# A change to a kernel

A Trainium2 kernel in raw Bass. Each change is traced through the code before it is run; then its result is given, and at the end why.

## The inputs

From the reference program:

~~~python
kernel_name = 'mk_vit_tower_d1_tok_img1024_r4_3a5fec'
~~~

The reference program's inputs, by name, type and shape:

~~~text
x: float32 [32, 3, 96, 96]
L0_tok_W_lin: float32 [256, 768]
L0_tok_b_lin: float32 [256]
L0_tok_class_token: float32 [1, 1, 256]
L0_tok_position_embeddings: float32 [1, 37, 256]
L0_attn_Wq: float32 [256, 256]
L0_attn_Wk: float32 [256, 256]
L0_attn_Wv: float32 [256, 256]
L0_attn_Wc: float32 [256, 256]
L0_ffn_w1: float32 [1024, 256]
L0_ffn_conv_w: float32 [1024, 1, 3]
L0_ffn_conv_b: float32 [1024]
L0_ffn_w2: float32 [256, 1024]
~~~

## The kernel

This version passes the check below. Parts that the changes do not touch are left out, as marked.

~~~python
import concourse.bass as bass
from concourse import mybir
from contextlib import ExitStack
def vit_tower(nc: bass.Bass, x, w_lin, b_lin, cls, pos, wq, wk, wv, wc, w1, conv_w, conv_b, w2, out):
    fp32 = mybir.dt.float32
    fp32r = mybir.dt.float32r
    bf16 = mybir.dt.bfloat16
    ALU = mybir.AluOpType
    ACT = mybir.ActivationFunctionType
    AX = mybir.AxisListType
    P = 128
    B, C, H, W = x.shape
    D, F = w_lin.shape
    HID = w1.shape[0]
    PS = 16
    HP, WP = H // PS, W // PS
    L = HP * WP + 1
    KF = F // P
    KD = D // P
    KH = HID // P
    HB = 16
    NHALF = B // HB
    TI = P // L
    SIZES = [9, 9, 9, 5]
    assert sum(SIZES) == B
    G = len(SIZES)
    FIRST = [sum(SIZES[:g]) for g in range(G)]
    T = [n * L for n in SIZES]
    TILES = [[(i * L, min(TI, n - i) * L) for i in range(0, n, TI)] for n in SIZES]
    NT = [len(tiles) for tiles in TILES]
    DONE = [sum(NT[:g]) for g in range(G + 1)]
    TM, NTM = max(T), max(NT)
    R = TI * L
    EPS_LN, EPS_K, EPS_Q = 1e-5, 1e-6, 1e-5
    ROUND = 1.5 * 2.0 ** 23
    QMAX = 127.0
    BANK = 512
    NPAIR = 4
    BY_POOL = (1, 3)
    def tiles(name, g):
        return [(name + "01", g)] + [(name + "2", g)] * (NT[g] > 2)
    def step_uses(g):
        f, e = g - 1, g - 2
        up, down, nxt = f >= 0, e >= 0, g + 1 < G
        use = [("v", g)] + (tiles("f2_", g - 3) if g >= 3 else []) + [("q", g)]
        use += [("emb01", g + 1)] * (nxt and g > 0) + [("xqT", f)] * up + [("w2T",)] * (g == 1)
        use += [("scale", e)] * down + [("x", 1, k) for k in range(KF)] * (g == 0)
        use += [("emb2", g + 1)] * (nxt and NT[min(g + 1, G - 1)] > 2)
        use += [("f1", f, i) for i in range(KH // 2 - 1)] * up + tiles("wc", g)
        use += [("w1T",)] * (g == 0) + [("f1", f, KH // 2 - 1)] * up + (tiles("f2_", e) if g == G - 1 else [])
        return use + [("hnT", g + 1), ("k", g + 1)] * nxt
    ring = [("lin", 0), ("lin", 1)] + [("x", 0, k) for k in range(KF)]
    ring += tiles("emb", 0) + [("wsum",), ("emb01", 1), ("hnT", 0), ("k", 0)]
    ring += [u for g in range(G) for u in step_uses(g)]
    ring += [("xqT", G - 1)] + [("f1", G - 1, i) for i in range(KH // 2)]
    ring += [("scale", G - 2), ("scale", G - 1)] + tiles("f2_", G - 2) + tiles("f2_", G - 1)
    pair_of = {key: n % NPAIR for n, key in enumerate(ring)}
    before = {key: ring[n - NPAIR] for n, key in enumerate(ring) if n >= NPAIR}
    with ExitStack() as ctx:
        def sb(name, shape, dt=fp32):
            return ctx.enter_context(nc.sbuf_tensor(name, shape, dt))
        def channels(name, k, dt=fp32, at=None):
            flat = sb(name, [P, k * TM], dt)[:, :] if at is None else at.bitcast(dt)
            return lambda g: flat[:, :k * T[g]].rearrange("p (k t) -> p k t", k=k)
        def sem(name):
            return ctx.enter_context(nc.semaphore(name))
        x_flat = sb("x_flat", [P, C * PS * W])
        x_sb = x_flat[:HB * HP, :].rearrange("p (c m) -> p c m", c=C)
        x_r = sb("x_r", [HB * HP, C, WP, PS * PS])
        lin_sb = sb("lin_sb", [P, KD, F])
        linT = sb("linT", [P, KF, D])
        wq_sb, wk_sb, wv_sb, wc_sb = (sb(n, [P, KD, D]) for n in ("wq_sb", "wk_sb", "wv_sb", "wc_sb"))
        w1q = sb("w1q", [P, KH, D], bf16)
        w2q = sb("w2q", [P, KD, HID], bf16)
        w1T = sb("w1T", [P, KD, KH, P], fp32r)
        w2T = sb("w2T", [P, KH, D], bf16)
        cw_sb = sb("cw_sb", [P, KH, 3])
        cb_sb = sb("cb_sb", [P, KH])
        pos_sb = sb("pos_sb", [R, D])
        add_sb = sb("add_sb", [R, D])
        ident = sb("ident", [P, P])
        ident_b = sb("ident_b", [P, P], bf16)
        ones = sb("ones", [P, P])
        image_start = sb("image_start", [P, KD * TM])
        minus_half = sb("minus_half", [P, NTM])
        round_sb = sb("round_sb", [P, 1])
        warm = sb("warm", [P, 1])
        wabs = sb("wabs", [P, 2])
        wmean = sb("wmean", [P, 2])
        wscale = sb("wscale", [P, 2])
        wstep = sb("wstep", [P, 2])
        xT = sb("xT", [P, KF, B * L])
        h1 = sb("h1", [R, 2, NTM, D])
        h2_all = sb("h2", [P, 3, NTM, D])
        h2 = h2_all[:R]
        o_sb = sb("o_sb", [R, 2, NTM, D])
        stats = sb("stats", [R, NTM, 6])
        mv = sb("mv", [R, NTM, 2])
        var1 = sb("var1", [R, NTM])
        nmean1 = sb("nmean1", [R, NTM])
        rstd1 = sb("rstd1", [R, NTM])
        hn = sb("hn", [R, NTM, D])
        hnT = channels("hnT", KD)
        k_sb = channels("k_sb", KD)
        kv_sb = channels("kv_sb", KD)
        ksum = channels("ksum", KD)
        kvsum = channels("kvsum", KD)
        krec = channels("krec", KD)
        mix = channels("mix", KD, fp32, x_flat[:, :KD * TM])
        tq = channels("tq", KD)
        o_t = channels("o_t", KD, fp32, x_flat[:, KD * TM:2 * KD * TM])
        stats2 = sb("stats2", [R, NTM, 6])
        mv2 = sb("mv2", [R, NTM, 2])
        var2 = sb("var2", [R, NTM])
        nmean2 = sb("nmean2", [R, NTM])
        rstd2 = sb("rstd2", [R, NTM])
        cen = sb("cen", [R, NTM, D])
        cmax = sb("cmax", [R, NTM])
        amax1 = sb("amax1", [R, NTM])
        step1 = sb("step1", [R, NTM])
        inv1 = sb("inv1", [R, NTM])
        fac1 = sb("fac1", [R, NTM])
        qr = sb("qr", [R, NTM, D])
        xq = sb("xq", [R, NTM, D])
        even = [t + t % 2 for t in T]
        xq_parts = [sb(name, [P, KD * max(even)], fp32r) for name in ("xq_hi", "xq_lo")]
        hi_padded, lo_padded = (
            lambda g, flat=flat: flat[:, :KD * even[g]].rearrange("p (k t) -> p k t", k=KD) for flat in xq_parts)
        xq_hi, xq_lo = (lambda g, part=part: part(g)[:, :, :T[g]] for part in (hi_padded, lo_padded))
        y_flat = sb("y", [P, KH * TM])
        y = channels("y", KH, fp32, y_flat[:, :])
        act_h = channels("act_h", KH, fp32, x_flat[:, 2 * KD * TM:(2 * KD + KH) * TM])
        hmax = sb("hmax", [P, TM])
        hmax_a = kv_sb(G - 1)[:, 0, :]
        amax2 = sb("amax2", [R, NTM])
        amc2 = sb("amc2", [R, NTM])
        inv2 = sb("inv2", [R, NTM])
        step2 = sb("step2", [R, 2, NTM])
        s_rep = sb("s_rep", [R, NTM, P])
        s_row = sb("s_row", [P, TM])
        z_flat = sb("z", [P, KH * TM])
        z = channels("z", KH, fp32, z_flat[:, :])
        w1_sb = z_flat[:, :KH * D]
        w2_sb = y_flat[:, :KD * HID]
        q2 = channels("q2", KH, bf16)
        spare = xT[:, :, :].rearrange("p k t -> p (k t)")
        last = [spare[:, i * KH * TM:(i + 1) * KH * TM] for i in range(2)] + [spare[:, 2 * KH * TM:2 * KH * TM + KH * TM // 2]]
        act_of, z_of, q2_of = ([buf(g) for g in range(G - 1)] + [channels("", KH, dt, at)(G - 1)] for buf, dt, at in (
            (act_h, fp32, last[0]), (z, fp32, last[1]), (q2, bf16, last[2])))
        pairs = [ctx.enter_context(nc.psum_tensor(f"pair{i}", [P, 2, BANK], fp32)) for i in range(NPAIR)]
        def pair(key):
            return pairs[pair_of[key]]
        x_in = [[sem(f"x_in{h}_{c}") for c in range(C)] for h in range(NHALF)]
        lin_in, attn_w_in, wc_in, w1_in, w2_in, conv_in = (sem(n) for n in (
            "lin_in", "attn_w_in", "wc_in", "w1_in", "w2_in", "conv_in"))
        pos_in, bias_in, cls_in, stored = sem("pos_in"), sem("bias_in"), sem("cls_in"), [sem("stored0"), sem("stored1")]
        ident_z, ident_ok, identb_ok, ones_ok, start_z, start_ok, xT_zero, small_ok, pos_ok = (sem(n) for n in (
            "ident_z", "ident_ok", "identb_ok", "ones_ok", "start_z", "start_ok", "xT_zero", "small_ok", "pos_ok"))
        lin_ps, lin_ok, wabs_ok, wsum_ps, wmean_d, wscale_ok = (sem(n) for n in (
            "lin_ps", "lin_ok", "wabs_ok", "wsum_ps", "wmean_d", "wscale_ok"))
        w1r_d, w2r_d, w1q_ok, w2q_ok, w1T_ps, w1T_ok, w2T_ps, w2T_ok = (sem(n) for n in (
            "w1r_d", "w2r_d", "w1q_ok", "w2q_ok", "w1T_ps", "w1T_ok", "w2T_ps", "w2T_ok"))
        x_ps, emb_ps, hnT_ps, k_ps, v_ps, q_ps, wc_ps, xqT_ps, f1_ps, max_ps, row_ps, f2_ps = (sem(n) for n in (
            "x_ps", "emb_ps", "hnT_ps", "k_ps", "v_ps", "q_ps", "wc_ps", "xqT_ps", "f1_ps", "max_ps", "row_ps",
            "f2_ps"))
        patches_ok, xT_ok, h1_ok, st1_ok, mv1_ok, var1_ok, rstd1_ok, hn_ok, hnT_ok = (sem(n) for n in (
            "patches_ok", "xT_ok", "h1_ok", "st1_ok", "mv1_ok", "var1_ok", "rstd1_ok", "hn_ok", "hnT_ok"))
        k_ok, kv_ok, keps_ok, ksum_ok, kvsum_ok, krec_ok, mix_ok, tq_ok, o_ok = (sem(n) for n in (
            "k_ok", "kv_ok", "keps_ok", "ksum_ok", "kvsum_ok", "krec_ok", "mix_ok", "tq_ok", "o_ok"))
        h2_ok, st2_ok, mv2_ok, var2_ok, rstd2_ok, cen_ok, cmax_ok, am1_ok, amc1_ok, inv1_ok, fac1_ok = (
            sem(n) for n in ("h2_ok", "st2_ok", "mv2_ok", "var2_ok", "rstd2_ok", "cen_ok", "cmax_ok", "am1_ok",
                             "amc1_ok", "inv1_ok", "fac1_ok"))
        qr_ok, xq_ok, hi_ok, lo_ok = (sem(n) for n in ("qr_ok", "xq_ok", "hi_ok", "lo_ok"))
        tap1_ok, tap0_ok, conv_ok, silu_ok, hmax_ok, am2_ok, amc2_ok, inv2_ok, step2_ok, rep_ok, row_ok = (
            sem(n) for n in ("tap1_ok", "tap0_ok", "conv_ok", "silu_ok", "hmax_ok", "am2_ok", "amc2_ok", "inv2_ok",
                             "step2_ok", "rep_ok", "row_ok"))
        z_ok, q2_ok, out_ok, mv_init = sem("z_ok"), sem("q2_ok"), sem("out_ok"), sem("mv_init")
        tap2_ok, tap2_added, zv_ok, regrouped, gate_ok, hmaxh_ok, down_ok, last_ok = (
            sem(n) for n in (
            "tap2_ok", "tap2_added", "zv_ok", "regrouped", "gate_ok", "hmaxh_ok", "down_ok", "last_ok"))
        def emptied(key):
            what, n = key[0], (key[1] if len(key) > 1 else 0)
            two, all_ = DONE[n] + min(2, NT[n]), DONE[n + 1]
            return {
                "lin": (lin_ok, n + 1), "x": (xT_ok, n * KF + key[-1] + 1 if what == "x" else 0),
                "emb01": (h1_ok, two), "emb2": (h1_ok, all_), "hnT": (hnT_ok, n + 1),
                "k": (k_ok, n + 1), "v": (kv_ok, n + 1), "q": (tq_ok, n + 1),
                "wc01": (h2_ok, two), "wc2": (h2_ok, all_), "xqT": (lo_ok, n + 1),
                "wsum": (wmean_d, 1), "w1T": (w1T_ok, 1), "w2T": (w2T_ok, 1),
                "f1": (conv_ok, n * (KH // 2) + key[-1] + 1 if what == "f1" else 0), "scale": (row_ok, n + 1),
                "f2_01": (down_ok, two), "f2_2": (down_ok, all_),
            }[what]
        def by_pool(f, i):
            return i in BY_POOL and (f, i) < (G - 2, KH // 2 - 1)
        def own_taps(f, i):
            return 2 * sum(not by_pool(a, b) for a in range(f + 1) for b in range(KH // 2) if (a, b) < (f, i))
        def by_dve(f):
            return KH // 4 if f == G - 1 else 0
        x_v = x.rearrange("b c (hp p) w -> c b hp (p w)", p=PS)
        xT_v = xT[:, :, :].rearrange("p k (b l) -> p k b l", l=L)
        out_v = out.rearrange("b l d -> (b l) d")
        block = ctx.enter_context(nc.Block())
        @block.sync
        def _(sp):
            def load_x(half):
                for c in range(C):
                    if half >= 1:
                        sp.wait_ge(patches_ok, (half - 1) * C + c + 1)
                    sp.dma_start(x_sb[:, c, :], x_v[c, half * HB:(half + 1) * HB]).then_inc(x_in[half][c], 16)
            sp.dma_start(lin_sb[:, :, :], w_lin.rearrange("(k p) f -> p k f", p=P)).then_inc(lin_in, 16)
            load_x(0)
            for w_sb, w in ((wk_sb, wk), (wv_sb, wv), (wq_sb, wq)):
                sp.dma_start(w_sb[:, :, :], w.rearrange("(k p) e -> p k e", p=P)).then_inc(attn_w_in, 16)
            for i in range(TI):
                sp.dma_start(pos_sb[i * L:(i + 1) * L, :], pos[0]).then_inc(pos_in, 16)
                sp.dma_start(add_sb[i * L + 1:(i + 1) * L, :],
                             b_lin.unsqueeze(0).to_broadcast([L - 1, D])).then_inc(bias_in, 16)
            sp.dma_start(add_sb[0:(TI - 1) * L + 1:L, :], cls[0].to_broadcast([TI, D])).then_inc(cls_in, 16)
            sp.dma_start(w1_sb[:, :], w1.rearrange("(p j) d -> p (j d)", j=KH)).then_inc(w1_in, 16)
            sp.dma_start(w2_sb[:, :].rearrange("p (k h) -> p k h", k=KD),
                         w2.rearrange("(k p) h -> p k h", p=P)).then_inc(w2_in, 16)
            sp.dma_start(wc_sb[:, :, :], wc.rearrange("(k p) e -> p k e", p=P)).then_inc(wc_in, 16)
            sp.dma_start(cw_sb[:, :, :], conv_w.rearrange("(p j) o k -> p j (o k)", j=KH)).then_inc(conv_in, 16)
            sp.dma_start(cb_sb[:, :], conv_b.rearrange("(p j) -> p j", j=KH)).then_inc(conv_in, 16)
            load_x(1)
            for f in range(G):
                start = FIRST[f] * L
                for j, (t0, n) in enumerate(TILES[f]):
                    if f < G - 1:
                        sp.wait_ge(out_ok, DONE[f] + j + 1)
                    else:
                        sp.wait_ge(last_ok, j + 1)
                    sp.dma_start(out_v[start + t0:start + t0 + n, :], o_sb[:n, f % 2, j, :]).then_inc(stored[f % 2], 16)
            for par in range(2):
                sp.wait_ge(stored[par], 16 * sum(NT[par::2]))
        @block.gpsimd
        def _(pool):
            nc.gpsimd.memset(ident[:, :], 0.0).then_inc(ident_z, 1)
            pool.wait_ge(ident_z, 1)
            nc.gpsimd.affine_select(out=ident[:, :], in_=ident[:, :], compare_op=ALU.not_equal, fill=1.0, base=0,
                                    pattern=[[-1, P]], channel_multiplier=1).then_inc(ident_ok, 1)
            nc.gpsimd.memset(xT_v[:, :, :, 0], 0.0).then_inc(xT_zero, 1)
            pool.wait_ge(ident_ok, 1)
            nc.gpsimd.tensor_copy(ident_b[:, :], ident[:, :]).then_inc(identb_ok, 1)
            nc.gpsimd.memset(ones[:, :], 1.0).then_inc(ones_ok, 1)
            nc.gpsimd.memset(round_sb[:, :], ROUND)
            nc.gpsimd.memset(minus_half[:, :], -0.5).then_inc(small_ok, 1)
            nc.gpsimd.memset(image_start[:, :], 1.0).then_inc(start_z, 1)
            pool.wait_ge(start_z, 1)
            nc.gpsimd.memset(image_start[:, :].rearrange("p (i l) -> p i l", l=L)[:, :, 0], 0.0).then_inc(start_ok, 1)
            pool.wait_ge(pos_in, 16 * TI)
            pool.wait_ge(bias_in, 16 * TI)
            pool.wait_ge(cls_in, 16)
            nc.gpsimd.tensor_tensor(pos_sb[:, :], pos_sb[:, :], add_sb[:, :], ALU.add).then_inc(pos_ok, 1)
            def inv_root(var, rstd, var_ok, rstd_ok, g):
                pool.wait_ge(var_ok, g + 1)
                nc.gpsimd.tensor_tensor(rstd[:, :], var[:, :], minus_half[:R, :], ALU.pow).then_inc(rstd_ok, 1)
            def regroup(half):
                for c in range(C):
                    pool.wait_ge(x_in[half][c], 16)
                    pool.wait_ge(x_ps, (half - 1) * KF + (c + 1) * KF // C)
                    nc.gpsimd.tensor_scalar(x_r[:, c, :, :].rearrange("r w (p q) -> r w p q", q=PS),
                                            x_sb[:, c, :].rearrange("r (p w q) -> r w p q", p=PS, q=PS), 1.0, 1.0,
                                            ALU.mult, ALU.mult).then_inc(regrouped, 1)
            def normalise(g):
                if g >= 1:
                    pool.wait_ge(hnT_ps, g)
                pool.wait_ge(rstd1_ok, g + 1)
                for j, (t0, n) in enumerate(TILES[g]):
                    nc.gpsimd.tensor_scalar(hn[:n, j, :], h1[:n, g % 2, j, :], nmean1[:n, j:j + 1],
                                            rstd1[:n, j:j + 1], ALU.add, ALU.mult).then_inc(hn_ok, 1)
            def centre(g):
                if g >= 1:
                    pool.wait_ge(qr_ok, DONE[g])
                pool.wait_ge(var2_ok, g + 1)
                for j, (t0, n) in enumerate(TILES[g]):
                    nc.gpsimd.tensor_scalar(cen[:n, j, :], h2[:n, g % 3, j, :], nmean2[:n, j:j + 1], 1.0, ALU.add,
                                            ALU.mult).then_inc(cen_ok, 1)
            def gate(g):
                pool.wait_ge(tq_ok, g + 1)
                nc.gpsimd.tensor_scalar(tq(g), tq(g), 1.0, 1.0, ALU.add, ALU.mult).then_inc(gate_ok, 1)
                pool.wait_ge(gate_ok, g + 1)
                pool.wait_ge(kvsum_ok, g + 1)
                if g >= 1:
                    pool.wait_ge(o_ok, g)
                nc.gpsimd.tensor_tensor(mix(g), kvsum(g), tq(g), ALU.mult).then_inc(mix_ok, 1)
            def round_tokens(g):
                if g >= 1:
                    pool.wait_ge(xqT_ps, g)
                pool.wait_ge(fac1_ok, g + 1)
                for j, (t0, n) in enumerate(TILES[g]):
                    pool.wait_ge(qr_ok, DONE[g] + j + 1)
                    nc.gpsimd.tensor_scalar(xq[:n, j, :], qr[:n, j, :], -ROUND, step1[:n, j:j + 1], ALU.add,
                                            ALU.mult).then_inc(xq_ok, 1)
            def add_last_tap(f, i):
                pool.wait_ge(conv_ok, f * (KH // 2) + i + 1)
                yv, uv = (t[:, 2 * i:2 * i + 2, :].rearrange("p k (i l) -> p k i l", l=L)[:, :, :, :L - 1]
                          for t in (y(f), act_of[f]))
                nc.gpsimd.tensor_tensor(yv, yv, uv, ALU.add).then_inc(tap2_added, 1)
            def add_residual(f):
                for j, (t0, n) in enumerate(TILES[f]):
                    pool.wait_ge(down_ok, DONE[f] + j + 1)
                    nc.gpsimd.tensor_tensor(o_sb[:n, f % 2, j, :], o_sb[:n, f % 2, j, :], h2[:n, f % 3, j, :],
                                            ALU.add).then_inc(out_ok, 1)
            def scale_hidden(f):
                pool.wait_ge(row_ok, f + 1)
                for i in range(by_dve(f), KH // 2):
                    if 1 <= f < G - 1:
                        pool.wait_ge(q2_ok, KH // 2 * (f - 1) + i + 1)
                    nc.gpsimd.tensor_tensor(z_of[f][:, 2 * i:2 * i + 2, :], act_of[f][:, 2 * i:2 * i + 2, :],
                                            s_row[:, :T[f]].unsqueeze(1).to_broadcast([P, 2, T[f]]),
                                            ALU.mult).then_inc(z_ok, 1)
            pool.wait_ge(small_ok, 1)
            inv_root(var1, rstd1, var1_ok, rstd1_ok, 0)
            normalise(0)
            pool.wait_ge(wscale_ok, 1)
            for n, (w_sb, w_in, r_d) in enumerate(((w1_sb, w1_in, w1r_d), (w2_sb, w2_in, w2r_d))):
                pool.wait_ge(w_in, 16)
                nc.gpsimd.tensor_scalar(w_sb[:, :], w_sb[:, :], wscale[:, n:n + 1], ROUND, ALU.mult,
                                        ALU.add).then_inc(r_d, 1)
                pool.wait_ge(r_d, 1)
                nc.gpsimd.tensor_scalar(w_sb[:, :], w_sb[:, :], -ROUND, 1.0, ALU.add, ALU.mult).then_inc(r_d, 1)
            regroup(1)
            for g in range(G):
                f, e = g - 1, g - 2
                if f >= 0:
                    round_tokens(f)
                gate(g)
                if e >= 0:
                    scale_hidden(e)
                if g + 1 < G:
                    inv_root(var1, rstd1, var1_ok, rstd1_ok, g + 1)
                    normalise(g + 1)
                if g < G - 1:
                    if f >= 0:
                        for i in BY_POOL:
                            add_last_tap(f, i)
                    centre(g)
                    inv_root(var2, rstd2, var2_ok, rstd2_ok, g)
                    if e >= 0:
                        add_residual(e)
            add_last_tap(G - 2, BY_POOL[0])
            centre(G - 1)
            inv_root(var2, rstd2, var2_ok, rstd2_ok, G - 1)
            round_tokens(G - 1)
# ... lines 346 to 350 left out
        def _(pe):
            def take(key):
                if key in before:
                    pe.wait_ge(*emptied(before[key]))
                return pair(key)
            def transpose_lin():
                pe.wait_ge(ident_ok, 1)
                pe.wait_ge(lin_in, 16)
                for n in range(2):
                    ps = take(("lin", n))
                    for k in range(4 * n, min(4 * n + 4, KF)):
                        for d in range(KD):
                            at = (k % 2) * D + d * P
                            last = nc.tensor.transpose(ps[:, (k % 4) // 2, at:at + P], lin_sb[:, d, k * P:(k + 1) * P],
                                                       ident[:, :])
                    last.then_inc(lin_ps, 1)
            def transpose_x(half):
                for k in range(KF):
                    c, f0 = k // 2, (k % 2) * P
                    pe.wait_ge(regrouped if half else patches_ok, c + 1)
                    ps = take(("x", half, k))
                    n = HB * HP
                    for wp in range(WP):
                        at = (wp % 3) * n
                        last = nc.tensor.transpose(ps[:, wp // 3, at:at + n], x_r[:, c, wp, f0:f0 + P], ident[:n, :n])
                    last.then_inc(x_ps, 1)
            def embed(g, j):
                t0, n = TILES[g][j]
                pe.wait_ge(xT_ok, KF * ((FIRST[g] + (t0 + n) // L - 1) // HB + 1))
                ps = take(("emb01" if j == 0 else "emb2", g)) if j != 1 else pair(("emb01", g))
                for k in range(KF):
                    last = nc.tensor.matmul(ps[:n, j % 2, :D], xT[:, k, FIRST[g] * L + t0:FIRST[g] * L + t0 + n], linT[:, k, :],
                                            start=(k == 0), stop=(k == KF - 1))
                last.then_inc(emb_ps, 1)
            def to_channels(g, key, src, src_ok, signal):
                ps = take((key, g))
                for j, (t0, n) in enumerate(TILES[g]):
                    pe.wait_ge(src_ok, DONE[g] + j + 1)
                    for d in range(KD):
                        last = nc.tensor.transpose(ps[:, d, t0:t0 + n], src[:n, j, d * P:(d + 1) * P], ident[:n, :n])
                last.then_inc(signal, 1)
            def project(g, key, w_sb, signal):
                ps = take((key, g))
                pe.wait_ge(hnT_ok, g + 1)
                for e in range(KD):
                    for d in range(KD):
                        last = nc.tensor.matmul(ps[:, e, :T[g]], w_sb[:, d, e * P:(e + 1) * P], hnT(g)[:, d, :],
                                                start=(d == 0), stop=(d == KD - 1))
                last.then_inc(signal, 1)
            def attn_out(g):
                pe.wait_ge(o_ok, g + 1)
                for j, (t0, n) in enumerate(TILES[g]):
                    if j != 1:
                        ps = take(("wc01" if j == 0 else "wc2", g))
                    for d in range(KD):
                        last = nc.tensor.matmul(ps[:n, j % 2, :D], o_t(g)[:, d, t0:t0 + n], wc_sb[:, d, :],
                                                start=(d == 0), stop=(d == KD - 1))
                    last.then_inc(wc_ps, 1)
# ... lines 409 to 421 left out
            def ffn_max(f):
                pe.wait_ge(hmax_ok, f + 1)
                ps = take(("scale", f))
                for j, (t0, n) in enumerate(TILES[f]):
                    last = nc.tensor.transpose(ps[:n, 0, j * P:(j + 1) * P], hmax[:, t0:t0 + n], ident[:, :])
                last.then_inc(max_ps, 1)
            def ffn_row(f):
                pe.wait_ge(rep_ok, f + 1)
                ps = pair(("scale", f))
                for j, (t0, n) in enumerate(TILES[f]):
                    last = nc.tensor.transpose(ps[:, 1, t0:t0 + n], s_rep[:n, j, :], ident[:n, :n])
                last.then_inc(row_ps, 1)
            def ffn_down(f):
                pe.wait_ge(w2T_ok, 1)
                ps = take(("f2_01", f))
                banks = [ps[:, 0], ps[:, 1]] + ([take(("f2_2", f))[:, 0]] if NT[f] > 2 else [])
                for k in range(KH):
                    pe.wait_ge(q2_ok, KH // 2 * f + k // 2 + 1)
                    for ps, (t0, n) in zip(banks, TILES[f]):
                        last = nc.tensor.matmul(ps[:n, :D], q2_of[f][:, k, t0:t0 + n], w2T[:, k, :],
                                                start=(k == 0), stop=(k == KH - 1))
                        if k == KH - 1:
                            last.then_inc(f2_ps, 1)
            def weight_sum():
                pe.wait_ge(wabs_ok, 2)
                pe.wait_ge(ones_ok, 1)
                ps = take(("wsum",))
                nc.tensor.matmul(ps[:, 0, 0:2], ones[:, :], wabs[:, :], start=True, stop=True).then_inc(wsum_ps, 1)
            def transpose_up_weights():
                pe.wait_ge(identb_ok, 1)
                pe.wait_ge(w1q_ok, 1)
                ps = take(("w1T",))[:, :, :].bitcast(bf16)
                for d in range(KD):
                    for k in range(KH):
                        last = nc.tensor.transpose(ps[:, d, k * P:(k + 1) * P], w1q[:, k, d * P:(d + 1) * P],
                                                   ident_b[:, :])
                last.then_inc(w1T_ps, 1)
            def transpose_down_weights():
                pe.wait_ge(w2q_ok, 1)
                ps = take(("w2T",))[:, :, :].bitcast(bf16)
                w2v = w2q[:, :, :].rearrange("p d (c k) -> p d k c", k=KH)
                for k in range(KH):
                    for d in range(KD):
                        at = (k % 4) * D + d * P
                        last = nc.tensor.transpose(ps[:, k // 4, at:at + P], w2v[:, d, k, :], ident_b[:, :])
                last.then_inc(w2T_ps, 1)
            transpose_lin()
# ... lines 469 to 535 left out
            def collect_x(half):
                for k in range(KF):
                    act.wait_ge(x_ps, half * KF + k + 1)
                    n = HB * HP
                    for b in range(2):
                        dst = xT_v[:, k, half * HB:(half + 1) * HB, 1:].rearrange("p b (hp wp) -> p wp b hp", wp=WP)
                        last = nc.scalar.copy(dst[:, 3 * b:3 * b + 3],
                                              pair(("x", half, k))[:, b, :3 * n].rearrange(
                                                  "p (w b h) -> p w b h", w=3, b=HB))
                    last.then_inc(xT_ok, 1)
            def evacuate(key, ps_ready, count, dst, done):
                act.wait_ge(ps_ready, count)
                nc.scalar.copy(dst, pair(key)[:, :, :T[key[1]]]).then_inc(done, 1)
            def keys_exp(g):
                act.wait_ge(k_ps, g + 1)
                if g >= 1:
                    act.wait_ge(ksum_ok, g)
                nc.scalar.activation(k_sb(g), pair(("k", g))[:, :, :T[g]], ACT.Exp).then_inc(k_ok, 1)
            def query_tanh(g):
                act.wait_ge(q_ps, g + 1)
                if g >= 1:
                    act.wait_ge(o_ok, g)
                nc.scalar.activation(tq(g), pair(("q", g))[:, :, :T[g]], ACT.Tanh, scale=0.5).then_inc(tq_ok, 1)
            def scale_tokens(g):
                act.wait_ge(fac1_ok, g + 1)
                if g >= 1:
                    act.wait_ge(xq_ok, DONE[g])
                for j, (t0, n) in enumerate(TILES[g]):
                    nc.scalar.activation(qr[:n, j, :], cen[:n, j, :], ACT.Identity, bias=round_sb[:n, :],
                                         scale=fac1[:n, j:j + 1]).then_inc(qr_ok, 1)
# ... lines 566 to 582 left out
            def silu(f, i):
                act.wait_ge(conv_ok, f * (KH // 2) + i + 1)
                if by_pool(f, i):
                    act.wait_ge(tap2_added, f * len(BY_POOL) + BY_POOL.index(i) + 1)
                if 1 <= f < G - 1:
                    act.wait_ge(z_ok, (f - 1) * (KH // 2) + i + 1)
                    act.wait_ge(hmax_ok, f)
                nc.scalar.activation(act_of[f][:, 2 * i:2 * i + 2, :], y(f)[:, 2 * i:2 * i + 2, :],
                                     ACT.Silu).then_inc(silu_ok, 1)
            def scale_down(f):
                act.wait_ge(step2_ok, f + 1)
                for j, (t0, n) in enumerate(TILES[f]):
                    act.wait_ge(f2_ps, DONE[f] + j + 1)
                    if f >= 2:
                        act.wait_ge(stored[f % 2], 16 * sum(NT[f % 2:f:2]))
                    ps = pair(("f2_01" if j < 2 else "f2_2", f))
                    nc.scalar.activation(o_sb[:n, f % 2, j, :], ps[:n, j % 2, :D], ACT.Copy,
                                         scale=step2[:n, f % 2, j:j + 1]).then_inc(down_ok, 1)
            def scale_row(f):
                act.wait_ge(inv2_ok, f + 1)
                nc.scalar.copy(s_rep[:, :, :], inv2[:, :].unsqueeze(2).to_broadcast([R, NTM, P])).then_inc(rep_ok, 1)
                act.wait_ge(row_ps, f + 1)
                if f >= 1:
                    act.wait_ge(z_ok, f * (KH // 2))
                nc.scalar.copy(s_row[:, :T[f]], pair(("scale", f))[:, 1, :T[f]]).then_inc(row_ok, 1)
            def weight_sums():
                magnitudes = h2_all[:, :, :, :].rearrange("p a b d -> p (a b d)")[:, :KH * D]
                for n, (w_sb, w_in) in enumerate(((w1_sb, w1_in), (w2_sb, w2_in))):
                    act.wait_ge(w_in, 16)
                    if n >= 1:
                        act.wait_ge(wabs_ok, n)
                    nc.scalar.activation(magnitudes, w_sb[:, :], ACT.Abs, accum_out=wabs[:, n:n + 1]).then_inc(wabs_ok, 1)
            def collect_hi(g):
                act.wait_ge(xqT_ps, g + 1)
                if g >= 1:
                    act.wait_ge(f1_ps, g * (KH // 2))
                nc.scalar.copy(xq_hi(g), pair(("xqT", g))[:, :, :T[g]]).then_inc(hi_ok, 1)
# ... lines 620 to 622 left out
            def keys(g):
                if g >= 1:
                    act.wait_ge(q_ps, g)
                evacuate(("hnT", g), hnT_ps, g + 1, hnT(g), hnT_ok)
                if g == 1:
                    act.wait_ge(w1T_ps, 1)
                    nc.scalar.copy(w1T[:, :, :, :].rearrange("p d k c -> p d (k c)"),
                                   pair(("w1T",))[:, :, :].bitcast(bf16)).then_inc(w1T_ok, 1)
                keys_exp(g)
# ... lines 632 to 675 left out
        def _(dve):
            def regroup(half):
                for c in range(C):
                    dve.wait_ge(x_in[half][c], 16)
                    nc.vector.tensor_copy(x_r[:, c, :, :].rearrange("r w (p q) -> r w p q", q=PS),
                                          x_sb[:, c, :].rearrange("r (p w q) -> r w p q", p=PS, q=PS)).then_inc(
                                              patches_ok, 1)
            def embed_add(g, j):
                    t0, n = TILES[g][j]
                    if g >= 2:
                        dve.wait_ge(h2_ok, DONE[g - 1])
                    dve.wait_ge(emb_ps, DONE[g] + j + 1)
                    ps = pair(("emb01" if j < 2 else "emb2", g))
                    nc.vector.tensor_tensor(h1[:n, g % 2, j, :], ps[:n, j % 2, :D], pos_sb[:n, :], ALU.add).then_inc(h1_ok, 1)
            def moments(g, src, src_ok, st, mvv, nmean, var, st_ok, mv_ok, var_ok):
                for j, (t0, n) in enumerate(TILES[g]):
                    if src is h1 and g == 0:
                        continue
                    dve.wait_ge(src_ok, DONE[g] + j + 1)
                    nc.vector.bn_stats(st[:n, j, :], src[:n, g % src.shape[1], j, :]).then_inc(st_ok, 1)
                for j, (t0, n) in enumerate(TILES[g]):
                    dve.wait_ge(st_ok, DONE[g] + j + 1)
                    nc.vector.bn_aggr(mvv[:n, j, :], st[:n, j, :]).then_inc(mv_ok, 1)
                dve.wait_ge(mv_ok, DONE[g + 1])
                nc.vector.tensor_scalar(nmean[:, :], mvv[:, :, 0], -1.0, None, ALU.mult)
                nc.vector.tensor_scalar(var[:, :], mvv[:, :, 1], EPS_LN, None, ALU.add).then_inc(var_ok, 1)
            def key_values(g):
                dve.wait_ge(v_ps, g + 1)
                dve.wait_ge(k_ok, g + 1)
                nc.vector.tensor_tensor(kv_sb(g), pair(("v", g))[:, :, :T[g]], k_sb(g), ALU.mult).then_inc(kv_ok, 1)
                first = k_sb(g).rearrange("p d (i l) -> p d i l", l=L)[:, :, :, 0]
                dve.wait_ge(kv_ok, g + 1)
                nc.vector.tensor_scalar(first, first, EPS_K, None, ALU.add).then_inc(keps_ok, 1)
            def running_sums(g):
                dve.wait_ge(start_ok, 1)
                dve.wait_ge(keps_ok, g + 1)
                nc.vector.tensor_tensor_scan(ksum(g).rearrange("p d t -> p (d t)"), image_start[:, :KD * T[g]],
                                             k_sb(g).rearrange("p d t -> p (d t)"), 0.0, ALU.mult,
                                             ALU.add).then_inc(ksum_ok, 1)
                nc.vector.tensor_tensor_scan(kvsum(g).rearrange("p d t -> p (d t)"), image_start[:, :KD * T[g]],
                                             kv_sb(g).rearrange("p d t -> p (d t)"), 0.0, ALU.mult,
                                             ALU.add).then_inc(kvsum_ok, 1)
            def keys_reciprocal(g, d):
                dve.wait_ge(ksum_ok, g + 1)
                nc.vector.reciprocal(krec(g)[:, d, :], ksum(g)[:, d, :]).then_inc(krec_ok, 1)
            def running_mean(g):
                dve.wait_ge(krec_ok, KD * (g + 1))
                dve.wait_ge(mix_ok, g + 1)
                if g >= 1:
                    dve.wait_ge(wc_ps, DONE[g])
                nc.vector.tensor_tensor(o_t(g), mix(g), krec(g), ALU.mult).then_inc(o_ok, 1)
            def residual(g):
                if g >= 3:
                    dve.wait_ge(out_ok, DONE[g - 2])
                for j, (t0, n) in enumerate(TILES[g]):
                    dve.wait_ge(wc_ps, DONE[g] + j + 1)
                    ps = pair(("wc01" if j < 2 else "wc2", g))
                    nc.vector.scalar_tensor_tensor(h2[:n, g % 3, j, :], ps[:n, j % 2, :D], 0.5, h1[:n, g % 2, j, :], ALU.mult,
                                                   ALU.add).then_inc(h2_ok, 1)
            def token_scales(g):
# ... lines 736 to 749 left out
                nc.vector.tensor_tensor(fac1[:, :], inv1[:, :], rstd2[:, :], ALU.mult)
                nc.vector.tensor_scalar(step1[:, :], step1[:, :], wmean[:R, 0:1], None, ALU.mult).then_inc(fac1_ok, 1)
            def collect_lo(g):
                dve.wait_ge(hi_ok, g + 1)
                nc.vector.tensor_tensor(xq_lo(g), pair(("xqT", g))[:, :, :T[g]], xq_hi(g).bitcast(fp32),
                                        ALU.subtract).then_inc(lo_ok, 1)
# ... lines 756 to 775 left out
            def hidden_max(f, halves=False):
                def over(k0, k1, to):
                    return nc.vector.tensor_reduce(to, act_of[f][:, k0:k1, :].rearrange("p k t -> p t k"), AX.X,
                                                   ALU.max, apply_absolute_value=True)
                if not halves:
# ... lines 781 to 792 left out
            def hidden_scales(f):
                dve.wait_ge(max_ps, f + 1)
                ps = pair(("scale", f))
                for j, (t0, n) in enumerate(TILES[f]):
                    last = nc.vector.tensor_reduce(amax2[:n, j:j + 1], ps[:n, 0, j * P:(j + 1) * P], AX.X, ALU.max)
                last.then_inc(am2_ok, 1)
                dve.wait_ge(am2_ok, f + 1)
                nc.vector.tensor_scalar(amc2[:, :], amax2[:, :], EPS_Q, 1.0 / QMAX, ALU.max, ALU.mult).then_inc(amc2_ok, 1)
                dve.wait_ge(amc2_ok, f + 1)
                nc.vector.reciprocal(inv2[:, :], amc2[:, :]).then_inc(inv2_ok, 1)
                nc.vector.tensor_scalar(step2[:, f % 2, :], amc2[:, :], wmean[:R, 1:2], None, ALU.mult).then_inc(step2_ok, 1)
            def quantise_hidden(f, i0=0, i1=KH // 2):
                for i in range(by_dve(f)):
# ... lines 806 to 818 left out
            def finish_last():
                f = G - 1
                dve.wait_ge(step2_ok, G)
                for j, (t0, n) in enumerate(TILES[f]):
                    dve.wait_ge(f2_ps, DONE[f] + j + 1)
                    if f >= 2:
                        dve.wait_ge(stored[f % 2], 16 * sum(NT[f % 2:f:2]))
                    ps = pair(("f2_01" if j < 2 else "f2_2", f))
                    nc.vector.scalar_tensor_tensor(o_sb[:n, f % 2, j, :], ps[:n, j % 2, :D], step2[:n, f % 2, j:j + 1],
                                                   h2[:n, f % 3, j, :], ALU.mult, ALU.add).then_inc(last_ok, 1)
            regroup(0)
            for flat in xq_parts:
                nc.vector.memset(flat[:, :].bitcast(fp32), 0.0)
            for t in (mv, mv2, cmax, amax2):
                last = nc.vector.memset(t[:, :, :] if len(t.shape) == 3 else t[:, :], 1.0)
            last.then_inc(mv_init, 1)
            dve.wait_ge(mv_init, 1)
            def first_moments(g):
                moments(g, h1, h1_ok, stats, mv, nmean1, var1, st1_ok, mv1_ok, var1_ok)
            def second_moments(g):
                moments(g, h2, h2_ok, stats2, mv2, nmean2, var2, st2_ok, mv2_ok, var2_ok)
            def clip_weights(w_sb, wqq, r_d, ok):
                dve.wait_ge(r_d, 2)
                nc.vector.tensor_scalar(wqq[:, :, :].rearrange("p a b -> p (a b)"), w_sb[:, :], 1.0, -1.0, ALU.min,
                                        ALU.max).then_inc(ok, 1)
# ... lines 844 to 914 left out
_INS = ['x', 'L0_tok_W_lin', 'L0_tok_b_lin', 'L0_tok_class_token', 'L0_tok_position_embeddings', 'L0_attn_Wq',
        'L0_attn_Wk', 'L0_attn_Wv', 'L0_attn_Wc', 'L0_ffn_w1', 'L0_ffn_conv_w', 'L0_ffn_conv_b', 'L0_ffn_w2']
_OUTS = [((32, 37, 256), 'float32')]
def kernel(**inputs):
# ... lines 919 to 924 left out
    for name in _INS:
        a = _np.ascontiguousarray(inputs[name])
        arrays[f"in_{name}_dram"] = a
        args.append(nc.dram_tensor(f"in_{name}_dram", a.shape, _mybir.dt.from_np(a.dtype), kind="ExternalInput").ap())
    for i, (shape, dtype) in enumerate(_OUTS):
        dt = _mybir.dt.from_np(_np.dtype(dtype))
        args.append(nc.dram_tensor(f"out_{i}_dram", shape, dt, kind="ExternalOutput").ap())
    vit_tower(nc, *args)
    r = _run(nc, [arrays], core_ids=[0])
    got = tuple(r.results[0][f"out_{i}_dram"] for i in range(len(_OUTS)))
    return got[0]
~~~

## The check

Each version is built for the chip and then run in the instruction-level simulator with its race detector on. The run must end, and the outputs must be finite and agree with the reference within bounds. A version can fail by a data race, a semaphore race, a deadlock, NaN or inf, wrong values, a read of memory that it has not written, or a refusal by the build. The simulator fills memory that was never written with NaN and refuses most reads of bytes that still belong to an earlier tile.

## Change 1, to the kernel above

~~~diff
--- before.py
+++ after.py
@@ -21,7 +21,7 @@
     HB = 16
     NHALF = B // HB
     TI = P // L
-    SIZES = [9, 9, 9, 5]
+    SIZES = [8, 9, 8, 7]
     assert sum(SIZES) == B
     G = len(SIZES)
     FIRST = [sum(SIZES[:g]) for g in range(G)]
~~~

### Trace

1. The diff has one hunk: `SIZES` goes from [9, 9, 9, 5] to [8, 9, 8, 7]. The sum is still 32. It touches `FIRST`, `T`, `TILES`, `NT`, `DONE`, the PSUM `ring`, every `channels` view, `even`, and the counts derived from them.

2. Numbers: out is (32, 37, 256), so L=37, D=256, KD=2, TI=3, R=111. WP=6 and KF=6; BY_POOL (1, 3) and the four-column packing of w2T fit KH=8. T goes from [333, 333, 333, 185] to [296, 333, 296, 259]. FIRST=[0, 8, 17, 25]; NT goes from [3, 3, 3, 2] to [3, 3, 3, 3]; DONE=[0, 3, 6, 9, 12]. TM=333 and NTM=3 are unchanged, so allocations stay, except that `even` is [296, 334, 296, 260] with the same maximum. Space does not move.

3. Bounds of aliases. xT holds 6*1184=7104 words per partition; `last` ends at 5328+1332=6660. In x_flat, act_h ends at 1332+2664=3996 of 4608. `hmax_a` becomes 259 wide, matching T[3]. No overrun.

4. Does a partial tile read unwritten rows? Group 0 now has n=74 in tile 2, so rows 74..110 of mv, mv2, cmax and amax2 are unwritten by data. `for t in (mv, mv2, cmax, amax2)` memsets them to 1.0, and the printed full-row operations on `var`, `nmean` and `amc2` derive from those. token_scales is partly left out. The pad columns of xq_hi/xq_lo for groups 1 and 3 hold memset zeros or older finite data.

5. Does embedding wait for the right x half? Group 1 covers images 8..16. Tiles 0 and 1 end at 10 and 13, half 0; tile 2 ends at 16, needing xT_ok 12. The ring puts ("emb01", 1) before half 1 and ("emb2", 1) after it, as with 9 images.

6. Does the ring deadlock? New keys are emb2 of 3, wc2 of 3 and f2_2 of 3. In step 2, emb2 of 3 waits for q of 2 (tq_ok 3), f1(1,0) for h1_ok 11, f1(1,2) for row_ok 1, and wc01 of 2 for h1_ok 12. In step 3, f1(2,3) waits for f1(2,1), f2_2 of 1 for h2_ok 11, and xqT of 3 for h2_ok 12. At the end f2_2 of 3 waits for row_ok 4. All name earlier work; the PE main sequence is left out.

7. Per-chunk reuse of shared views: `channels` packs with stride T[g], so chunk i covers 2*T[g]*i onward. Formerly group 0→1→2 used equal strides. Now group 0 chunks are [0,592), [592,1184), [1184,1776), ... and group 1 chunks are [0,666), [666,1332), .... Chunk i of group 1 reaches into chunk i+1 of group 0. Groups 1→2 shrink, so chunk i only meets chunks up to i; group 3 has separate act, z and q2.

8. y: can conv(1,0) overwrite y(0) chunk 1 before silu(0,1) reads it? The ring has ("scale", 0) before f1(1,·), and ffn_max waits `hmax_ok` 1, which covers all of group 0's activation. Ordered.

9. z: scale_hidden(1) waits only q2_ok 1 for chunk 0, while chunk 1 of z(0) is read by quantisation. It follows gate(3), which needs tq_ok 4, which needs q(3). The PE takes f2 of group 0 before q(3), and ffn_down(0) waits for q2_ok 4. That closes it.

10. act_h: silu(1,0) waits `z_ok, (f - 1) * (KH // 2) + i + 1` = 1, and hmax_ok 1. It then writes act words [0,666). Pool's scale_hidden(0), i=1, reads act_of[0] words [592,1184) and raises z_ok to 2 only when done. Does conv_ok 5 imply z_ok 2? Group 1's conv needs round_tokens(1), which Pool issues before scale_hidden(0). ring's row_ok 1 also precedes the scaling. Neither orders it.

11. Other closers: silu(1,1) and silu(1,3) wait for tap2_added, which Pool issues after scale_hidden(0); silu(1,0) has no such wait, since 0 is not in BY_POOL. An ACT wait through hn(3) and hnT(3) would close it only if keys(3) preceded silu(1,0). The main ACT and DVE orders are left out, so an incidental order remains possible. The Trainium skill's overview says engines are independent and unsynchronised access to the same memory is a hazard.

12. Weighing: space, bounds, halves and ring close. The printed chunk wait no longer covers words [592,666) of act_h between Pool's read for group 0 and ScalarE's write for group 1. The forecast is a data race there, with the unseen issue order as the residual doubt.

Verdict before the run: it fails with a data race (chance of passing: 20 in 100).

### Result

The version failed with a data race.

~~~text
RaceCondition: Single-core race (core 0)
WRITE(x_flat) without proper synchronization with prior op READ(x_flat) which is Pool instruction #59, but this WRITE is only synchronized with Pool instructions through #58.
Prior Instruction I-214 :  PL TensorTensor out=[dt.float32@z_set+1184:[[2664, 128], [1, 592]]] in=[dt.float32@x_flat_set+2516:[[4608, 128], [1, 592]], dt.float32@s_row_set:[[333, 128], [0, 2], [1, 296]]] op=AluOpType.mult  update:S[z_ok]++1
Current Instruction I-1200 : ACT Activation out=[dt.float32@x_flat_set+2331:[[4608, 128], [37, 9], [1, 36]]] in=[dt.float32@pair1_set+513:[[1024, 128], [37, 9], [1, 36]], 0, dt.float32@cw_sb_set+11:[[24, 128], [1, 1]], 0] func=ActivationFunctionType.Copy  update:S[tap2_ok]++1
~~~

## Trying a fix

Step 10 already found this fault: a group 1 chunk of `act_h` reaches past the group 0 chunk whose scaling was waited for. The message shows it one chunk later. Pool #59 reads from x_flat 2516 (1332 + 1184, chunk 2 of group 0); ScalarE's tap write starts at 2331 (1332 + 3 * 333) and is ordered only through #58. A fixed channel pitch of `TM` supplies matching chunks.

~~~diff
--- before.py
+++ after.py
@@ -130,5 +130,6 @@
         y_flat = sb("y", [P, KH * TM])
         y = channels("y", KH, fp32, y_flat[:, :])
-        act_h = channels("act_h", KH, fp32, x_flat[:, 2 * KD * TM:(2 * KD + KH) * TM])
+        act_flat = x_flat[:, 2 * KD * TM:(2 * KD + KH) * TM]
+        act_h = lambda g: act_flat.rearrange("p (k t) -> p k t", k=KH)[:, :, :T[g]]
         hmax = sb("hmax", [P, TM])
         hmax_a = kv_sb(G - 1)[:, 0, :]
~~~

Every group's chunk i now stays inside words 666i to 666(i + 1) of act_h, so each per-chunk wait on `z_ok` covers the bytes again, for the tap write and for `silu` alike. Space is unchanged. Steps 8 and 9 keep y and z ordered. The risks are a left-out line that flattens act_of across channels, which a padded view may not allow, and a second fault from the third tile of group 3. Both seem less likely than a pass. Chance of passing: 77 in 100.

The patched version passed the check.

The run confirms that `act_h` at a fixed pitch clears the race; no chip ran it. It cures the fault with sizes kept and no wait added. "Every group's chunk i" is too wide: `act_of[3]` is `channels("", KH, dt, at)(G - 1)`, still at pitch 259 in its own buffer. That `z_ok` covers the tap write was guessed from left-out lines. y, z and q2 keep the `T[g]` stride and rely on longer orders.

## Why change 1 failed

The rule is the message's: a write must be ordered after each earlier read of the same bytes. A count of finished pairs guards a pair's bytes only while the new pair overlaps no old pair that the count leaves out. Before the change the three groups sharing `act_h` all had T=333, so pair i met only pair i. The Trainium skill's architecture overview says the engines are independent and unsynchronised access to the same memory is a real hazard. A chip could scale overwritten activations.

The trace in hindsight. Steps 7 and 10 decided it. The place differs from the reported one: steps 10 and 12 named silu(1,0) against the i=1 multiply, and the trace never listed the earlier ACT write of the tap 2 product into `act_of`, although `add_last_tap` reads it back as `uv`; its writer is left out. Step 11's `tap2_added` wait guards the silu, not this write. The failing run settles the doubt about an incidental order for the reported pair; for silu(1,0) it stays open. Steps 8 and 9 leaned on left-out lines of hidden_max and quantise_hidden; the patched version kept y and z as they were and passed, which fits them.

To carry over. When group sizes become unequal, recompute the byte range of each chunk in every buffer packed by group size, and check that a per-chunk reuse wait covers every old chunk the new one overlaps. List all writers of that buffer, including those using it as scratch.
